# A change to a kernel

A Trainium2 kernel in Tile for eight cores. Each change is traced through the code before it is run; then its result is given, and at the end why.

## The inputs

From the reference program:

~~~python
kernel_name = 'mk_cond_seq_d1_seqx_r2_a3c5b6'
~~~

The reference program's inputs, by name, type and shape, before any split over the cores:

~~~text
x: bfloat16 [2, 2048, 576]
cond_1152: bfloat16 [2, 576]
L0_cond_w_mod: bfloat16 [576, 3456]
L0_cond_b_mod: bfloat16 [3456]
L0_cond_w_qkv: bfloat16 [576, 1728]
L0_cond_b_qkv: bfloat16 [1728]
L0_cond_g_q: bfloat16 [36]
L0_cond_g_k: bfloat16 [36]
L0_cond_w_proj: bfloat16 [576, 576]
L0_cond_b_proj: bfloat16 [576]
L0_cond_w1: bfloat16 [576, 2304]
L0_cond_b1: bfloat16 [2304]
L0_cond_w2: bfloat16 [2304, 576]
L0_cond_b2: bfloat16 [576]
~~~

## The kernel

This version passes the check below.

~~~python
import concourse.bass as bass
import concourse.tile as tile
from concourse import mybir
from concourse.kernels.custom_comms import mesh
from concourse.masks import make_identity
BF = mybir.dt.bfloat16
F32 = mybir.dt.float32
AF = mybir.ActivationFunctionType
ALU = mybir.AluOpType
AX = mybir.AxisListType
GROUP = [list(range(8))]
EPS = 1e-6
H = 576
NT = 16
NS = 9
def input_shard_spec():
    return {}
def kernel(tc, ins, outs):
    nc = tc.nc
    x = ins["x"]
    cond = ins["cond_1152"]
    w_mod, b_mod = ins["L0_cond_w_mod"], ins["L0_cond_b_mod"]
    w_qkv, b_qkv = ins["L0_cond_w_qkv"], ins["L0_cond_b_qkv"]
    g_q, g_k = ins["L0_cond_g_q"], ins["L0_cond_g_k"]
    w_proj, b_proj = ins["L0_cond_w_proj"], ins["L0_cond_b_proj"]
    w1, b1 = ins["L0_cond_w1"], ins["L0_cond_b1"]
    w2, b2 = ins["L0_cond_w2"], ins["L0_cond_b2"]
    out = outs[0]
    pid = nc.sync.partition_id()
    bq = pid // 4
    hg = pid & 3
    from collections import deque
    from contextlib import ExitStack
    es = ExitStack()
    cst = es.enter_context(tc.sbuf_pool(name="cst", bufs=1))
    wk = es.enter_context(tc.sbuf_pool(name="wk", bufs=2))
    pp1 = es.enter_context(tc.sbuf_pool(name="pp1", bufs=1))
    ov = es.enter_context(tc.sbuf_pool(name="ov", bufs=1))
    dr = es.enter_context(tc.tile_pool(name="dr", bufs=2, space=bass.MemoryType.DRAM))
    epool = es.enter_context(tc.sbuf_pool(name="ep", bufs=19))
    ps_s = es.enter_context(tc.psum_pool(name="ps_s", bufs=2))
    ps_av = es.enter_context(tc.psum_pool(name="ps_av", bufs=1))
    ps_bg = es.enter_context(tc.psum_pool(name="ps_bg", bufs=2))
    es.enter_context(tc.manual_schedule(engines={mybir.EngineType.PE, mybir.EngineType.Activation, mybir.EngineType.DVE}))
    def bg_f32(cols=512):
        return ps_bg.tile([128, cols], F32, name="bg")
    def bg_bf():
        return ps_bg.tile([128, 1024], BF, name="bg")
    nc.scalar.preload_act_table_set("natural_log_exp_and_others")
    c3 = cst.tile([3, H], BF, name="c3")
    nc.sync.dma_start(out=c3[0:2, :], in_=cond[:, :])
    nc.sync.dma_start(out=c3[2:3, :], in_=cond[bass.ds(bq, 1), :])
    wma = ov.tile([128, 5, 2 * H], BF, name="wma", offset=0)
    bmrow = cst.tile([1, 6 * H], BF, name="bmrow")
    nc.scalar.dma_start(out=wma[:, 0:4, :], in_=w_mod[0:512, 0 : 2 * H].rearrange("(k p) c -> p k c", p=128))
    nc.scalar.dma_start(out=wma[0:64, 4, :], in_=w_mod[512:576, 0 : 2 * H])
    nc.gpsimd.dma_start(out=bmrow[:, :], in_=b_mod[:].unsqueeze(0))
    xt = ov.tile([128, NT, H], BF, name="xt", offset=20736)
    xT = ov.tile([128, 5, 2048], BF, name="xT", offset=43776)
    def load_x(t0, t1):
        nc.sync.dma_start(
            out=xt[:, t0:t1, :],
            in_=x[bass.ds(bq, 1), t0 * 128 : t1 * 128, :].rearrange("o (t p) f -> p (o t) f", p=128),
        )
    def load_xT(a, b):
        for k in range(5):
            f0 = k * 128 if k < 4 else H - 128
            nc.sync.dma_start_transpose(
                out=xT[:, k, a:b], in_=x[bass.ds(bq, 1), a:b, f0 : f0 + 128].rearrange("o t f -> (o t) f")
            )
    wraw = ov.tile([128, 5, 432], BF, name="wraw", offset=11520)
    brow = cst.tile([1, 432], BF, name="brow")
    for part in range(3):
        cs = slice(part * 144, part * 144 + 144)
        src = bass.ds(hg * 144 + part * H, 144)
        nc.sync.dma_start(out=wraw[:, 0:4, cs], in_=w_qkv[0:512, src].rearrange("(k p) c -> p k c", p=128))
        nc.sync.dma_start(out=wraw[64:128, 4, cs], in_=w_qkv[512:576, src])
    load_x(0, 4)
    load_xT(0, 1024)
    nc.sync.dma_start(
        out=brow[:, :].rearrange("o (t c) -> o t c", t=3),
        in_=b_qkv[:].rearrange("(o t c) -> o t c", o=1, t=3)[:, :, bass.ds(hg * 144, 144)],
    )
    load_x(4, 8)
    load_xT(1024, 2048)
    load_x(8, 16)
    nc.gpsimd.memset(wraw[0:64, 4, :], 0.0)
    gg = cst.tile([128, 2], BF, name="gg")
    nc.gpsimd.memset(gg[:], 1.0)
    ident = cst.tile([128, 128], BF, name="ident")
    make_identity(nc, ident[:])
    ones = cst.tile([128, 128], BF, name="ones")
    nc.gpsimd.memset(ones[:], 1.0)
    mhalf = cst.tile([128, 16], F32, name="mhalf")
    nc.gpsimd.memset(mhalf[:], -0.5)
    vaug = cst.tile([128, NT, 4, 37], BF, name="vaug")
    nc.gpsimd.memset(vaug[:, :, :, 36:37], 1.0)
    qns = []
    for i in range(4):
        q = cst.tile([128, 2, 8, 64], BF, name=f"qn{i}")
        nc.gpsimd.memset(q[:], 0.0)
        nc.gpsimd.memset(q[:, :, 4:8, 36:37], 1.0)
        qns.append(q)
    for half in range(2):
        nc.gpsimd.dma_start(out=gg[half * 64 : half * 64 + 36, 0:1], in_=g_q[:].unsqueeze(1))
        nc.gpsimd.dma_start(out=gg[half * 64 : half * 64 + 36, 1:2], in_=g_k[:].unsqueeze(1))
    epsv = cst.tile([128, 1], F32, name="epsv")
    nc.gpsimd.memset(epsv[:], EPS)
    eps36 = cst.tile([128, 1], F32, name="eps36")
    nc.gpsimd.memset(eps36[:], 36.0 * EPS)
    gvec = cst.tile([128, 1], F32, name="gvec")
    nc.gpsimd.memset(gvec[:], 1.0)
    def rsqrt(t, src, eps):
        nc.scalar.activation(t, src, AF.Ln, bias=eps[:])
        nc.scalar.activation(t, t, AF.Exp, scale=-0.5)
    for half in range(2):
        sl = slice(half * 64, half * 64 + 36)
        nc.gpsimd.tensor_tensor(out=gvec[sl], in0=gg[sl, 0:1], in1=gg[sl, 1:2], op=ALU.mult)
        nc.gpsimd.tensor_scalar(out=gvec[sl], in0=gvec[sl], scalar1=6.0, scalar2=None, op0=ALU.mult)
    KP = [128, 128, 128, 128, 64]
    pc = bg_bf()
    for k in range(5):
        nc.tensor.transpose(pc[0 : KP[k], k * 4 : k * 4 + 3], c3[0:3, k * 128 : k * 128 + KP[k]], ident[0:3, 0:3])
    cT = cst.tile([128, 5, 4], F32, name="cT")
    eT = cst.tile([128, 5, 4], F32, name="eT")
    siluT = cst.tile([128, 5, 4], BF, name="siluT")
    siluM = cst.tile([128, 5, 128], BF, name="siluM")
    nc.vector.memset(cT[:], 0.0)
    nc.vector.tensor_copy(cT[:, 0:4, 0:3], pc[:, 0:16].rearrange("p (k j) -> p k j", j=4)[:, :, 0:3])
    nc.vector.tensor_copy(cT[0:64, 4, 0:3], pc[0:64, 16:19])
    nc.scalar.activation(eT[:], cT[:], AF.Exp, scale=-1.0)
    nc.vector.tensor_scalar(out=eT[:], in0=eT[:], scalar1=1.0, scalar2=None, op0=ALU.add)
    nc.vector.reciprocal(out=eT[:], in_=eT[:])
    nc.vector.tensor_tensor(out=siluT[:], in0=cT[:], in1=eT[:], op=ALU.mult)
    wc = cst.tile([128, 5, 432], BF, name="wc")
    wmean = cst.tile([128, 5, 8], F32, name="wmean")
    nc.vector.tensor_reduce(
        out=wmean[:], in_=wraw[:, :, 0:288].rearrange("p s (h d) -> p s h d", d=36), axis=AX.X, op=ALU.add
    )
    nc.vector.tensor_scalar(out=wmean[:], in0=wmean[:], scalar1=-1.0 / 36.0, scalar2=None, op0=ALU.mult)
    for s in range(5):
        nc.gpsimd.tensor_tensor(
            out=wc[:, s, 0:288].rearrange("p (h d) -> p h d", d=36),
            in0=wraw[:, s, 0:288].rearrange("p (h d) -> p h d", d=36),
            in1=wmean[:, s, :].unsqueeze(2).to_broadcast([128, 8, 36]),
            op=ALU.add,
        )
    nc.vector.tensor_copy(wc[:, :, 288:432], wraw[:, :, 288:432])
    rst = cst.tile([128, NT], F32, name="rst")
    smv = cst.tile([128, NT, 2], F32, name="smv")
    def stats(t0, t1):
        for t in range(t0, t1):
            st = wk.tile([128, 2, 6], F32, name="st")
            for hf in range(2):
                nc.vector.bn_stats(out=st[:, hf, :], in_=xt[:, t, hf * 288 : hf * 288 + 288])
            nc.vector.bn_aggr(out=smv[:, t, :], in_=st[:, :, :])
    def stats_r(t0, t1):
        rsqrt(rst[:, t0:t1], smv[:, t0:t1, 1], epsv)
    pm = bg_f32()
    def mod_col(v):
        for s in range(5):
            f0 = s * 128 if s < 4 else H - 128
            j = v * 5 + s
            ws = slice(v * H + f0, v * H + f0 + 128)
            for k in range(6):
                nc.tensor.matmul(
                    pm[:, j : j + 1],
                    lhsT=wma[0 : KP[k], k, ws] if k < 5 else bmrow[0:1, ws],
                    rhs=siluT[0 : KP[k], k, 2:3] if k < 5 else ones[0:1, 0:1],
                    start=(k == 0),
                    stop=(k == 5),
                    skip_group_check=True,
                )
    mod_col(1)
    mod_col(0)
    sc1 = cst.tile([128, 5], F32, name="sc1")
    shb = cst.tile([128, 5], F32, name="shb")
    ssM = cst.tile([128, 2, 5, 128], BF, name="ssM")
    stats(0, 4)
    stats_r(0, 4)
    nc.vector.tensor_scalar(out=sc1[:], in0=pm[:, 5:10], scalar1=1.0, scalar2=None, op0=ALU.add)
    nc.vector.tensor_copy(ssM[:, 0, :, :], sc1[:].unsqueeze(2).to_broadcast([128, 5, 128]))
    nc.vector.tensor_copy(shb[:], pm[:, 0:5])
    pcs = bg_f32()
    for s in range(5):
        nc.tensor.matmul(pcs[:, 0:432], lhsT=ssM[:, 0, s, :], rhs=wc[:, s, :], start=(s == 0), stop=(s == 4))
    ncs = cst.tile([128, 432], F32, name="ncs")
    nc.vector.tensor_copy(ssM[:, 1, :, :], shb[:].unsqueeze(2).to_broadcast([128, 5, 128]))
    nc.vector.tensor_scalar(out=ncs[:], in0=pcs[:, 0:432], scalar1=-1.0 / H, scalar2=None, op0=ALU.mult)
    pb = bg_f32()
    for s in range(5):
        nc.tensor.matmul(pb[:, 0:432], lhsT=ssM[:, 1, s, :], rhs=wc[:, s, :], start=(s == 0), stop=False)
    nc.tensor.matmul(pb[:, 0:432], lhsT=ones[0:1, :], rhs=brow[0:1, :], start=False, stop=True)
    wq = cst.tile([128, 5, 432], BF, name="wq")
    nc.gpsimd.memset(wq[0:64, 4, :], 0.0)
    for s in range(4):
        nc.vector.scalar_tensor_tensor(
            out=wq[:, s, :], in0=wc[:, s, :], scalar=sc1[:, s : s + 1], in1=ncs[:], op0=ALU.mult, op1=ALU.add
        )
    wsc = cst.tile([128, 432], F32, name="wsc")
    hi = slice(64, 128)
    nc.gpsimd.tensor_scalar(out=wsc[hi], in0=wc[hi, 4, :], scalar1=sc1[hi, 4:5], scalar2=None, op0=ALU.mult)
    nc.gpsimd.tensor_tensor(out=wq[hi, 4, :], in0=wsc[hi], in1=ncs[hi], op=ALU.add)
    bias = cst.tile([128, 432], F32, name="bias")
    bmean = cst.tile([128, 8], F32, name="bmean")
    nc.vector.tensor_copy(bias[:], pb[:, 0:432])
    nc.vector.tensor_reduce(
        out=bmean[:], in_=bias[:, 0:288].rearrange("p (h d) -> p h d", d=36), axis=AX.X, op=ALU.add
    )
    nc.vector.tensor_scalar(out=bmean[:], in0=bmean[:], scalar1=-1.0 / 36.0, scalar2=None, op0=ALU.mult)
    nc.vector.tensor_tensor(
        out=bias[:, 0:288].rearrange("p (h d) -> p h d", d=36),
        in0=bias[:, 0:288].rearrange("p (h d) -> p h d", d=36),
        in1=bmean[:].unsqueeze(2).to_broadcast([128, 8, 36]),
        op=ALU.add,
    )
    for b in range(2):
        nc.gpsimd.tensor_copy(
            siluM[:, :, b * 64 : b * 64 + 64], siluT[:, :, b : b + 1].to_broadcast([128, 5, 64])
        )
    qT = cst.tile([128, 2, 2048], BF, name="qT")
    kT = cst.tile([128, 2, 2048], BF, name="kT")
    qks, sss = {}, {}
    def qkv_a(m):
        qk = wk.tile([128, 2, 288], BF, name="qk", bufs=4)
        for u in range(2):
            t = 2 * m + u
            pq = bg_f32()
            for s in range(5):
                nc.tensor.matmul(
                    pq[:, 0:432],
                    lhsT=xT[:, s, t * 128 : t * 128 + 128],
                    rhs=wq[:, s, :],
                    start=(s == 0),
                    stop=(s == 4),
                )
            nc.vector.scalar_tensor_tensor(
                out=qk[:, u, :],
                in0=pq[:, 0:288],
                scalar=rst[:, t : t + 1],
                in1=bias[:, 0:288],
                op0=ALU.mult,
                op1=ALU.add,
            )
            nc.scalar.activation(
                vaug[:, t, :, 0:36],
                pq[:, 288:432].rearrange("p (h d) -> p h d", d=36),
                AF.Copy,
                scale=rst[:, t : t + 1],
            )
        sq = wk.tile([128, 2, 288], BF, name="sq")
        nc.gpsimd.tensor_tensor(out=sq[:], in0=qk[:], in1=qk[:], op=ALU.mult)
        qks[m] = (qk, sq)
    def qkv_b(m):
        qk, sq = qks[m]
        ss = wk.tile([128, 16], F32, name="ss")
        nc.vector.tensor_reduce(
            out=ss[:], in_=sq[:].rearrange("p u (h d) -> p (u h) d", d=36), axis=AX.X, op=ALU.add
        )
        rsqrt(ss[:], ss[:], eps36)
        sss[m] = ss
    def qkv_c(m):
        qk, sq = qks[m]
        nc.vector.tensor_tensor(
            out=qns[m % 4][:].rearrange("p u h e -> p (u h) e")[:, :, 0:36],
            in0=qk[:].rearrange("p u (h d) -> p (u h) d", d=36),
            in1=sss[m][:].unsqueeze(2).to_broadcast([128, 16, 36]),
            op=ALU.mult,
        )
    def qkt(m):
        qn = qns[m % 4]
        pt = bg_bf()
        for u in range(2):
            for g in range(4):
                nc.tensor.transpose(
                    pt[:, (g * 2 + u) * 128 : (g * 2 + u) * 128 + 128],
                    qn[:, u, 2 * g : 2 * g + 2, :].rearrange("p h e -> p (h e)"),
                    ident[:],
                )
        tok = slice(m * 256, m * 256 + 256)
        nc.vector.tensor_scalar(
            out=qT[:, :, tok],
            in0=pt[:, 0:512].rearrange("p (g t) -> p g t", g=2),
            scalar1=gvec[:],
            scalar2=None,
            op0=ALU.mult,
        )
        nc.scalar.activation(kT[:, :, tok], pt[:, 512:1024].rearrange("p (g t) -> p g t", g=2), AF.Copy)
    w1s = ov.tile([128, 10, 9 * 128], BF, name="w1s", offset=20736)
    w2s = ov.tile([128, 18, H], BF, name="w2s", offset=0)
    wps = cst.tile([72, 8, H], BF, name="wps")
    gm = {}
    def late_loads():
        nc.sync.dma_start(out=wps[:], in_=w_proj[:, :].rearrange("(k p) c -> p k c", p=72))
        nc.gpsimd.memset(w1s[:, 9, :], 0.0)
        for half in range(2):
            sl = slice(half * 64, half * 64 + 64)
            cs = slice(half * 1152, half * 1152 + 1152)
            nc.sync.dma_start(out=w1s[sl, 0:9, :], in_=w1[:, cs].rearrange("(s p) c -> p s c", p=64))
            nc.sync.dma_start(out=w1s[half * 64 : half * 64 + 1, 9, :], in_=b1[cs].unsqueeze(0))
        nc.sync.dma_start(out=w2s[:], in_=w2[:, :].rearrange("(k p) c -> p k c", p=128))
    wmb = {}
    def load_mod(v):
        wmb[v] = ov.tile([128, 5, H], BF, name=f"wmb{v}", offset=(v % 2) * 5760)
        nc.sync.dma_start(
            out=wmb[v][:, 0:4, :], in_=w_mod[0:512, v * H : v * H + H].rearrange("(k p) c -> p k c", p=128)
        )
        nc.sync.dma_start(out=wmb[v][0:64, 4, :], in_=w_mod[512:576, v * H : v * H + H])
    def mod_vec(v, n):
        if n == 0:
            gm[v] = cst.tile([128, H], F32, name=f"gm{v}")
        t = gm[v]
        p = bg_f32()
        ns = slice(n * 288, n * 288 + 288)
        for k in range(6):
            nc.tensor.matmul(
                p[:, 0:288],
                lhsT=siluM[0 : KP[k], k, :] if k < 5 else ones[0:1, :],
                rhs=wmb[v][0 : KP[k], k, ns] if k < 5 else bmrow[0:1, v * H + n * 288 : v * H + n * 288 + 288],
                start=(k == 0),
                stop=(k == 5),
            )
        nc.vector.tensor_scalar(
            out=t[:, ns], in0=p[:, 0:288], scalar1=1.0 if v == 4 else 0.0, scalar2=None, op0=ALU.add
        )
    gbp = cst.tile([128, H], F32, name="gbp")
    gb2 = cst.tile([128, H], F32, name="gb2")
    xr = {}
    def bias_vec(bvec, v, dst):
        bb = pp1.tile([128, H], BF, name="bb")
        nc.sync.dma_start(out=bb[:], in_=bvec[:].unsqueeze(0).to_broadcast([128, H]))
        nc.gpsimd.tensor_tensor(out=dst[:], in0=bb[:], in1=gm[v][:], op=ALU.mult)
    def emit_s(c, pair, kt):
        S = ps_s.tile([128, 2, 512], F32, name="S")
        for h in range(2):
            sl = slice(h * 64, h * 64 + 64)
            nc.tensor.matmul(
                S[:, h, :],
                lhsT=kT[sl, pair, kt * 128 : kt * 128 + 128],
                rhs=qT[sl, pair, c * 512 : c * 512 + 512],
                start=True,
                stop=True,
            )
        E = epool.tile([128, 2, 512], BF, name="E")
        nc.scalar.activation(E[:], S[:], AF.Exp)
        return E
    acc = {}
    def emit_av(c, pair, kt, E):
        if kt == 0:
            acc["a"] = ps_av.tile([128, 8, 37], F32, name="accA")
            acc["b"] = ps_av.tile([128, 8, 37], F32, name="accB")
        for h in range(2):
            for j in range(4):
                for half, key in ((0, "a"), (1, "b")):
                    sl = slice(half * 64, half * 64 + 64)
                    nc.tensor.matmul(
                        acc[key][:, h * 4 + j, :],
                        lhsT=E[sl, h, j * 128 : j * 128 + 128],
                        rhs=vaug[sl, kt, 2 * pair + h, :],
                        start=(kt == 0 and h == 0 and j == 0),
                        stop=(kt == NT - 1),
                        skip_group_check=True,
                    )
    O = {}
    def finish_unit(c, pair):
        if pair == 0:
            O[c] = wk.tile([128, 4, 4, 36], BF, name="O")
        t = wk.tile([128, 8, 37], F32, name="ot")
        r = wk.tile([128, 8], F32, name="orr")
        nc.vector.tensor_copy(t[:], acc["a"][:])
        nc.vector.tensor_tensor(out=t[:], in0=t[:], in1=acc["b"][:], op=ALU.add)
        nc.vector.reciprocal(out=r[:], in_=t[:, :, 36])
        nc.vector.tensor_tensor(
            out=t[:, :, 0:36], in0=t[:, :, 0:36], in1=r[:].unsqueeze(2).to_broadcast([128, 8, 36]), op=ALU.mult
        )
        nc.vector.tensor_tensor(
            out=O[c][:, :, 2 * pair : 2 * pair + 2, :].rearrange("p j h d -> p h j d"),
            in0=t[:, :, 0:36].rearrange("p (h j) d -> p h j d", h=2),
            in1=bias[:, 288 + pair * 72 : 288 + pair * 72 + 72]
            .rearrange("p (h d) -> p h d", h=2)
            .unsqueeze(2)
            .to_broadcast([128, 2, 4, 36]),
            op=ALU.add,
        )
    def exchange(c):
        rc = wk.tile([128, 4, 2, 72], BF, name="rc")
        if c < 2:
            nc.gpsimd.tensor_copy(rc[:, 0, 0, 0:20].rearrange("p (k t) -> p k t", k=5), xT[:, :, 511::512])
        mesh.tile_mesh_alltoall_device(
            tc,
            rc[:].rearrange("p j g d -> p (j g d)"),
            O[c][:].rearrange("p j h d -> p (j h d)"),
            "R (S a) f -> S (R a) f",
            replica_groups=GROUP,
        )
        return rc
    def load_res(c):
        xo = wk.tile([128, H], BF, name="xo")
        for b in range(2):
            nc.sync.dma_start(
                out=xo[b * 64 : b * 64 + 64, :],
                in_=x[b, c * 512 : (c + 1) * 512, :]
                .rearrange("(j s a) f -> s j a f", j=4, s=8)[bass.ds(pid, 1)]
                .rearrange("s j a f -> (s j) a f"),
            )
        r = wk.tile([128, H], F32, name="xr")
        nc.gpsimd.tensor_tensor(out=r[:], in0=xo[:], in1=gbp[:], op=ALU.add)
        xr[c] = r
    def post(c, rc):
        for _ in range(5):
            yield
        pt = bg_bf()
        for j in range(4):
            for g in range(2):
                nc.tensor.transpose(pt[0:72, (g * 4 + j) * 128 : (g * 4 + j) * 128 + 128], rc[:, j, g, :], ident[:])
        oT = pp1.tile([72, 2, 4, 2, 4, 16], BF, name="oT")
        for g in range(2):
            nc.vector.tensor_copy(
                oT[:, g, :, :, :, :].rearrange("p h b j a -> p j b h a"),
                pt[0:72, g * 512 : g * 512 + 512].rearrange("p (j b h a) -> p j b h a", j=4, b=2, h=4),
            )
        yield
        yield
        y = ov.tile([128, H], F32, name="y", offset=43776)
        pps = [bg_f32(), bg_f32()]
        for n in range(2):
            pp = pps[n]
            ns = slice(n * 288, n * 288 + 288)
            for i in range(8):
                nc.tensor.matmul(
                    pp[:, 0:288],
                    lhsT=oT[:, i % 2, i // 2, :, :, :].rearrange("p b j a -> p (b j a)"),
                    rhs=wps[:, i, ns],
                    start=(i == 0),
                    stop=(i == 7),
                )
                if i == 3:
                    yield
            nc.vector.tensor_tensor(out=y[:, ns], in0=pp[:, 0:288], in1=gm[2][:, ns], op=ALU.mult)
            yield
        nc.vector.tensor_tensor(out=y[:], in0=y[:], in1=xr[c][:], op=ALU.add)
        st = wk.tile([128, 2, 6], F32, name="st2")
        mv = wk.tile([128, 2], F32, name="mv2")
        rs = wk.tile([128, 1], F32, name="rs2")
        for hf in range(2):
            nc.vector.bn_stats(out=st[:, hf, :], in_=y[:, hf * 288 : hf * 288 + 288])
        nc.vector.bn_aggr(out=mv[:], in_=st[:])
        nc.gpsimd.tensor_scalar(out=rs[:], in0=mv[:, 1:2], scalar1=EPS, scalar2=None, op0=ALU.add)
        nc.gpsimd.tensor_tensor(out=rs[:], in0=rs[:], in1=mhalf[:, 0:1], op=ALU.pow)
        xm = ov.tile([128, H], F32, name="xm", offset=46080)
        xn = pp1.tile([128, H], BF, name="xn")
        nc.vector.scalar_tensor_tensor(
            out=xm[:], in0=y[:], scalar=mv[:, 0:1], in1=gm[4][:], op0=ALU.subtract, op1=ALU.mult
        )
        nc.vector.scalar_tensor_tensor(
            out=xn[:], in0=xm[:], scalar=rs[:], in1=gm[3][:], op0=ALU.mult, op1=ALU.add
        )
        yb = ov.tile([128, H], F32, name="yb", offset=48384)
        nc.gpsimd.tensor_tensor(out=yb[:], in0=y[:], in1=gb2[:], op=ALU.add)
        for _ in range(5):
            yield
        x2 = pp1.tile([128, NS, 128], BF, name="x2T")
        for lo, hi in ((0, 5), (5, 9)):
            px = bg_bf()
            for s in range(lo, hi):
                for u in range(2):
                    nc.tensor.transpose(
                        px[u * 64 : u * 64 + 64, (s - lo) * 128 : (s - lo) * 128 + 128],
                        xn[:, s * 64 : s * 64 + 64],
                        ident[:],
                    )
            nc.vector.tensor_copy(x2[:, lo:hi, :].rearrange("p s t -> p (s t)"), px[:, 0 : (hi - lo) * 128])
            yield
        yield
        hT = ov.tile([128, 2, 9, 128], BF, name="hT", offset=52992)
        hu = ov.tile([128, 2, 9, 128], BF, name="hu", offset=57600)
        ph = [bg_f32(), bg_f32()]
        def gelu_pre(f0, f1):
            h = hT[:, :, f0:f1, :]
            w = hu[:, :, f0:f1, :]
            nc.vector.tensor_tensor(out=w, in0=h, in1=h, op=ALU.mult)
            nc.vector.tensor_scalar(
                out=w, in0=w, scalar1=0.7978845608 * 0.044715, scalar2=0.7978845608, op0=ALU.mult, op1=ALU.add
            )
            nc.vector.tensor_tensor(out=w, in0=w, in1=h, op=ALU.mult)
        def gelu_act(f0, f1):
            w = hu[:, :, f0:f1, :]
            nc.scalar.activation(w, w, AF.Tanh)
        def gelu_post(f0, f1):
            h = hT[:, :, f0:f1, :]
            w = hu[:, :, f0:f1, :]
            nc.vector.tensor_scalar(out=w, in0=w, scalar1=0.5, scalar2=0.5, op0=ALU.mult, op1=ALU.add)
            nc.vector.tensor_tensor(out=h, in0=h, in1=w, op=ALU.mult)
        for f in range(9):
            q = f % 4
            for s in range(10):
                for u in range(2):
                    sl = slice(u * 64, u * 64 + 64)
                    nc.tensor.matmul(
                        ph[u][:, q * 128 : q * 128 + 128],
                        lhsT=w1s[sl, s, f * 128 : f * 128 + 128],
                        rhs=x2[sl, s, :] if s < 9 else ones[sl, :],
                        start=(s == 0),
                        stop=(s == 9),
                        skip_group_check=True,
                    )
            if f % 2 == 1 or f == 8:
                f0 = f - 1 if f < 8 else 8
                for u in range(2):
                    nc.vector.tensor_copy(
                        hT[:, u, f0 : f + 1, :].rearrange("p f t -> p (f t)"),
                        ph[u][:, (f0 % 4) * 128 : q * 128 + 128],
                    )
            yield
            if f == 4:
                gelu_pre(0, 4)
            if f == 6:
                gelu_act(0, 4)
            if f == 8:
                gelu_pre(4, 9)
                gelu_post(0, 4)
        z = ov.tile([128, H], F32, name="z", offset=50688)
        zo = pp1.tile([128, H], BF, name="zo")
        order = [u * 9 + f for f in range(9) for u in range(2)]
        for n in range(2):
            ns = slice(n * 288, n * 288 + 288)
            pz = [bg_f32(), bg_f32()]
            for i, f in enumerate(order):
                if n == 0 and i == 8:
                    yield
                    gelu_act(4, 9)
                    yield
                    yield
                    gelu_post(4, 9)
                    yield
                for u in range(2):
                    sl = slice(u * 64, u * 64 + 64)
                    nc.tensor.matmul(
                        pz[u][:, 0:288],
                        lhsT=hT[sl, f // 9, f % 9, :],
                        rhs=w2s[sl, f, ns],
                        start=(i == 0),
                        stop=(i == 17),
                    )
                if i % 4 == 3 or i == 17:
                    yield
            nc.vector.tensor_copy(z[:, ns], pz[0][:, 0:288])
            nc.vector.tensor_tensor(out=z[:, ns], in0=z[:, ns], in1=pz[1][:, 0:288], op=ALU.add)
            nc.gpsimd.tensor_tensor(out=z[:, ns], in0=z[:, ns], in1=gm[5][:, ns], op=ALU.mult)
            nc.gpsimd.tensor_tensor(out=zo[:, ns], in0=z[:, ns], in1=yb[:, ns], op=ALU.add)
        every = dr.tile([8, 128 * H], BF, name="every")
        mesh.tile_mesh_allgather_device(
            tc,
            every[:].rearrange("r (p f) -> (r p) f", f=H),
            zo[:],
            "R p f -> S (R p) f",
            replica_groups=GROUP,
        )
        for b in range(2):
            nc.sync.dma_start(
                out=out[b, c * 512 : (c + 1) * 512, :].rearrange("(j s a) f -> s j (a f)", j=4, s=8),
                in_=every[:, b * 64 * H : (b + 1) * 64 * H].rearrange("s (j e) -> s j e", j=4),
            )
    LAG = 2
    bgq = deque()
    avq = deque()
    held = []
    state = {"n": 0}
    def run_bg():
        while bgq:
            try:
                next(bgq[0])
                return
            except StopIteration:
                bgq.popleft()
    def drain_av(age, limit):
        k = 0
        while avq and k < limit and state["n"] - avq[0][0] >= age:
            _, c, pair, kt, E = avq.popleft()
            emit_av(c, pair, kt, E)
            k += 1
            if kt == NT - 1:
                finish_unit(c, pair)
                if pair == 1:
                    bgq.append(post(c, exchange(c)))
                    break
    def step(c, pair, kt, hold=False):
        E = emit_s(c, pair, kt)
        (held if hold else avq).append((state["n"], c, pair, kt, E))
        drain_av(LAG, 2)
        run_bg()
        state["n"] += 1
    qkv_a(0)
    qkv_a(1)
    qkv_b(0)
    stats(4, 8)
    stats_r(4, 8)
    qkv_c(0)
    qkv_a(2)
    qkv_b(1)
    qkt(0)
    qkv_c(1)
    qkv_a(3)
    qkv_b(2)
    qkt(1)
    stats(8, 16)
    stats_r(8, 16)
    def prep():
        load_mod(2)
        load_mod(3)
        yield
        yield
        mod_vec(2, 0)
        yield
        mod_vec(2, 1)
        load_mod(4)
        yield
        mod_vec(3, 0)
        yield
        mod_vec(3, 1)
        load_mod(5)
        bias_vec(b_proj, 2, gbp)
        yield
        yield
        mod_vec(4, 0)
        yield
        mod_vec(4, 1)
        late_loads()
        yield
        mod_vec(5, 0)
        yield
        mod_vec(5, 1)
        bias_vec(b2, 5, gb2)
        load_res(0)
        yield
    bgq.append(prep())
    for m in range(1, 8):
        kts = range(4) if m == 1 else (2 * m, 2 * m + 1)
        jobs = deque()
        if m + 1 < 8:
            jobs.append(lambda: qkv_c(m + 1))
        if m + 3 < 8:
            jobs.append(lambda: qkv_a(m + 3))
        if m + 1 < 8:
            jobs.append(lambda: qkt(m + 1))
        if m + 2 < 8:
            jobs.append(lambda: qkv_b(m + 2))
        for kt in kts:
            for pair in range(2):
                if jobs:
                    jobs.popleft()()
                step(0, pair, kt, hold=(pair == 1))
        while jobs:
            jobs.popleft()()
    avq.extend(held)
    for c in range(1, 4):
        load_res(c)
        for pair in range(2):
            for kt in range(NT):
                step(c, pair, kt)
    while avq:
        drain_av(0, 100)
    while bgq:
        run_bg()
    es.close()
~~~

## The check

Each version is built for the chip and then run in the instruction-level simulator with its race detector on. The run must end, and the outputs must be finite and agree with the reference within bounds. A version can fail by a data race, a semaphore race, a deadlock, NaN or inf, wrong values, a read of memory that it has not written, or a refusal by the build. The simulator fills memory that was never written with NaN and refuses most reads of bytes that still belong to an earlier tile. Tile gives a tile its slot at its first write; tiles of one tag take their slots in the order in which the code first writes them, while other ready work may be reordered; a deadlock over slots is found when the kernel is built.

## Change 1, to the kernel above

~~~diff
--- before.py
+++ after.py
@@ -37,11 +37,11 @@
     pp1 = es.enter_context(tc.sbuf_pool(name="pp1", bufs=1))
     ov = es.enter_context(tc.sbuf_pool(name="ov", bufs=1))
     dr = es.enter_context(tc.tile_pool(name="dr", bufs=2, space=bass.MemoryType.DRAM))
-    epool = es.enter_context(tc.sbuf_pool(name="ep", bufs=19))
+    epool = es.enter_context(tc.sbuf_pool(name="ep", bufs=18))
     ps_s = es.enter_context(tc.psum_pool(name="ps_s", bufs=2))
     ps_av = es.enter_context(tc.psum_pool(name="ps_av", bufs=1))
     ps_bg = es.enter_context(tc.psum_pool(name="ps_bg", bufs=2))
-    es.enter_context(tc.manual_schedule(engines={mybir.EngineType.PE, mybir.EngineType.Activation, mybir.EngineType.DVE}))
+    es.enter_context(tc.manual_schedule(engines={mybir.EngineType.PE, mybir.EngineType.Activation, mybir.EngineType.DVE, mybir.EngineType.Pool}))
     def bg_f32(cols=512):
         return ps_bg.tile([128, cols], F32, name="bg")
     def bg_bf():
@@ -52,9 +52,12 @@
     nc.sync.dma_start(out=c3[2:3, :], in_=cond[bass.ds(bq, 1), :])
     wma = ov.tile([128, 5, 2 * H], BF, name="wma", offset=0)
     bmrow = cst.tile([1, 6 * H], BF, name="bmrow")
-    nc.scalar.dma_start(out=wma[:, 0:4, :], in_=w_mod[0:512, 0 : 2 * H].rearrange("(k p) c -> p k c", p=128))
-    nc.scalar.dma_start(out=wma[0:64, 4, :], in_=w_mod[512:576, 0 : 2 * H])
     nc.gpsimd.dma_start(out=bmrow[:, :], in_=b_mod[:].unsqueeze(0))
+    def load_wma(eng, v):
+        vs = slice(v * H, v * H + H)
+        eng.dma_start(out=wma[:, 0:4, vs], in_=w_mod[0:512, vs].rearrange("(k p) c -> p k c", p=128))
+        eng.dma_start(out=wma[0:64, 4, vs], in_=w_mod[512:576, vs])
+    load_wma(nc.scalar, 1)
     xt = ov.tile([128, NT, H], BF, name="xt", offset=20736)
     xT = ov.tile([128, 5, 2048], BF, name="xT", offset=43776)
     def load_x(t0, t1):
@@ -75,6 +78,7 @@
         src = bass.ds(hg * 144 + part * H, 144)
         nc.sync.dma_start(out=wraw[:, 0:4, cs], in_=w_qkv[0:512, src].rearrange("(k p) c -> p k c", p=128))
         nc.sync.dma_start(out=wraw[64:128, 4, cs], in_=w_qkv[512:576, src])
+    load_wma(nc.sync, 0)
     load_x(0, 4)
     load_xT(0, 1024)
     nc.sync.dma_start(
@@ -93,14 +97,9 @@
     nc.gpsimd.memset(ones[:], 1.0)
     mhalf = cst.tile([128, 16], F32, name="mhalf")
     nc.gpsimd.memset(mhalf[:], -0.5)
-    vaug = cst.tile([128, NT, 4, 37], BF, name="vaug")
-    nc.gpsimd.memset(vaug[:, :, :, 36:37], 1.0)
+    vaug = cst.tile([128, NT, 4, 48], BF, name="vaug")
+    nc.gpsimd.memset(vaug[:, :, :, 36:48], 1.0)
     qns = []
-    for i in range(4):
-        q = cst.tile([128, 2, 8, 64], BF, name=f"qn{i}")
-        nc.gpsimd.memset(q[:], 0.0)
-        nc.gpsimd.memset(q[:, :, 4:8, 36:37], 1.0)
-        qns.append(q)
     for half in range(2):
         nc.gpsimd.dma_start(out=gg[half * 64 : half * 64 + 36, 0:1], in_=g_q[:].unsqueeze(1))
         nc.gpsimd.dma_start(out=gg[half * 64 : half * 64 + 36, 1:2], in_=g_k[:].unsqueeze(1))
@@ -110,13 +109,14 @@
     nc.gpsimd.memset(eps36[:], 36.0 * EPS)
     gvec = cst.tile([128, 1], F32, name="gvec")
     nc.gpsimd.memset(gvec[:], 1.0)
+    for i in range(4):
+        q = cst.tile([128, 2, 8, 64], BF, name=f"qn{i}")
+        nc.gpsimd.memset(q[:], 0.0)
+        nc.gpsimd.memset(q[:, :, 4:8, 36:37], 1.0)
+        qns.append(q)
     def rsqrt(t, src, eps):
         nc.scalar.activation(t, src, AF.Ln, bias=eps[:])
         nc.scalar.activation(t, t, AF.Exp, scale=-0.5)
-    for half in range(2):
-        sl = slice(half * 64, half * 64 + 36)
-        nc.gpsimd.tensor_tensor(out=gvec[sl], in0=gg[sl, 0:1], in1=gg[sl, 1:2], op=ALU.mult)
-        nc.gpsimd.tensor_scalar(out=gvec[sl], in0=gvec[sl], scalar1=6.0, scalar2=None, op0=ALU.mult)
     KP = [128, 128, 128, 128, 64]
     pc = bg_bf()
     for k in range(5):
@@ -139,13 +139,17 @@
     )
     nc.vector.tensor_scalar(out=wmean[:], in0=wmean[:], scalar1=-1.0 / 36.0, scalar2=None, op0=ALU.mult)
     for s in range(5):
-        nc.gpsimd.tensor_tensor(
+        (nc.vector if s < 3 else nc.gpsimd).tensor_tensor(
             out=wc[:, s, 0:288].rearrange("p (h d) -> p h d", d=36),
             in0=wraw[:, s, 0:288].rearrange("p (h d) -> p h d", d=36),
             in1=wmean[:, s, :].unsqueeze(2).to_broadcast([128, 8, 36]),
             op=ALU.add,
         )
-    nc.vector.tensor_copy(wc[:, :, 288:432], wraw[:, :, 288:432])
+    nc.scalar.activation(wc[:, :, 288:432], wraw[:, :, 288:432], AF.Copy)
+    for half in range(2):
+        sl = slice(half * 64, half * 64 + 36)
+        nc.gpsimd.tensor_tensor(out=gvec[sl], in0=gg[sl, 0:1], in1=gg[sl, 1:2], op=ALU.mult)
+        nc.gpsimd.tensor_scalar(out=gvec[sl], in0=gvec[sl], scalar1=6.0, scalar2=None, op0=ALU.mult)
     rst = cst.tile([128, NT], F32, name="rst")
     smv = cst.tile([128, NT, 2], F32, name="smv")
     def stats(t0, t1):
@@ -172,35 +176,36 @@
                     skip_group_check=True,
                 )
     mod_col(1)
-    mod_col(0)
     sc1 = cst.tile([128, 5], F32, name="sc1")
     shb = cst.tile([128, 5], F32, name="shb")
     ssM = cst.tile([128, 2, 5, 128], BF, name="ssM")
-    stats(0, 4)
-    stats_r(0, 4)
     nc.vector.tensor_scalar(out=sc1[:], in0=pm[:, 5:10], scalar1=1.0, scalar2=None, op0=ALU.add)
     nc.vector.tensor_copy(ssM[:, 0, :, :], sc1[:].unsqueeze(2).to_broadcast([128, 5, 128]))
-    nc.vector.tensor_copy(shb[:], pm[:, 0:5])
     pcs = bg_f32()
     for s in range(5):
         nc.tensor.matmul(pcs[:, 0:432], lhsT=ssM[:, 0, s, :], rhs=wc[:, s, :], start=(s == 0), stop=(s == 4))
+    mod_col(0)
+    stats(0, 2)
     ncs = cst.tile([128, 432], F32, name="ncs")
+    nc.vector.tensor_scalar(out=ncs[:], in0=pcs[:, 0:432], scalar1=-1.0 / H, scalar2=None, op0=ALU.mult)
+    wq = cst.tile([128, 5, 432], BF, name="wq")
+    nc.gpsimd.memset(wq[0:64, 4, :], 0.0)
+    wsc = cst.tile([128, 432], F32, name="wsc")
+    nc.gpsimd.tensor_scalar(out=wsc[:], in0=wc[:, 3, :], scalar1=sc1[:, 3:4], scalar2=None, op0=ALU.mult)
+    nc.gpsimd.tensor_tensor(out=wq[:, 3, :], in0=wsc[:], in1=ncs[:], op=ALU.add)
+    for s in (0, 1, 2, 4):
+        sl = slice(0, 128) if s < 4 else slice(64, 128)
+        nc.vector.scalar_tensor_tensor(
+            out=wq[sl, s, :], in0=wc[sl, s, :], scalar=sc1[sl, s : s + 1], in1=ncs[sl], op0=ALU.mult, op1=ALU.add
+        )
+    nc.vector.tensor_copy(shb[:], pm[:, 0:5])
     nc.vector.tensor_copy(ssM[:, 1, :, :], shb[:].unsqueeze(2).to_broadcast([128, 5, 128]))
-    nc.vector.tensor_scalar(out=ncs[:], in0=pcs[:, 0:432], scalar1=-1.0 / H, scalar2=None, op0=ALU.mult)
     pb = bg_f32()
     for s in range(5):
         nc.tensor.matmul(pb[:, 0:432], lhsT=ssM[:, 1, s, :], rhs=wc[:, s, :], start=(s == 0), stop=False)
     nc.tensor.matmul(pb[:, 0:432], lhsT=ones[0:1, :], rhs=brow[0:1, :], start=False, stop=True)
-    wq = cst.tile([128, 5, 432], BF, name="wq")
-    nc.gpsimd.memset(wq[0:64, 4, :], 0.0)
-    for s in range(4):
-        nc.vector.scalar_tensor_tensor(
-            out=wq[:, s, :], in0=wc[:, s, :], scalar=sc1[:, s : s + 1], in1=ncs[:], op0=ALU.mult, op1=ALU.add
-        )
-    wsc = cst.tile([128, 432], F32, name="wsc")
-    hi = slice(64, 128)
-    nc.gpsimd.tensor_scalar(out=wsc[hi], in0=wc[hi, 4, :], scalar1=sc1[hi, 4:5], scalar2=None, op0=ALU.mult)
-    nc.gpsimd.tensor_tensor(out=wq[hi, 4, :], in0=wsc[hi], in1=ncs[hi], op=ALU.add)
+    stats(2, 4)
+    stats_r(0, 4)
     bias = cst.tile([128, 432], F32, name="bias")
     bmean = cst.tile([128, 8], F32, name="bmean")
     nc.vector.tensor_copy(bias[:], pb[:, 0:432])
@@ -223,16 +228,17 @@
     qks, sss = {}, {}
     def qkv_a(m):
         qk = wk.tile([128, 2, 288], BF, name="qk", bufs=4)
+        early = ps_s.tile([128, 2, 512], F32, name="S") if m < 4 else None
         for u in range(2):
             t = 2 * m + u
-            pq = bg_f32()
-            for s in range(5):
+            pq = early[:, u, :] if m < 4 else bg_f32()[:]
+            for i, s in enumerate((0, 1, 2, 4, 3)):
                 nc.tensor.matmul(
                     pq[:, 0:432],
                     lhsT=xT[:, s, t * 128 : t * 128 + 128],
                     rhs=wq[:, s, :],
-                    start=(s == 0),
-                    stop=(s == 4),
+                    start=(i == 0),
+                    stop=(i == 4),
                 )
             nc.vector.scalar_tensor_tensor(
                 out=qk[:, u, :],
@@ -347,8 +353,8 @@
     acc = {}
     def emit_av(c, pair, kt, E):
         if kt == 0:
-            acc["a"] = ps_av.tile([128, 8, 37], F32, name="accA")
-            acc["b"] = ps_av.tile([128, 8, 37], F32, name="accB")
+            acc["a"] = ps_av.tile([128, 8, 48], F32, name="accA")
+            acc["b"] = ps_av.tile([128, 8, 48], F32, name="accB")
         for h in range(2):
             for j in range(4):
                 for half, key in ((0, "a"), (1, "b")):
@@ -367,8 +373,8 @@
             O[c] = wk.tile([128, 4, 4, 36], BF, name="O")
         t = wk.tile([128, 8, 37], F32, name="ot")
         r = wk.tile([128, 8], F32, name="orr")
-        nc.vector.tensor_copy(t[:], acc["a"][:])
-        nc.vector.tensor_tensor(out=t[:], in0=t[:], in1=acc["b"][:], op=ALU.add)
+        nc.vector.tensor_copy(t[:], acc["a"][:, :, 0:37])
+        nc.vector.tensor_tensor(out=t[:], in0=t[:], in1=acc["b"][:, :, 0:37], op=ALU.add)
         nc.vector.reciprocal(out=r[:], in_=t[:, :, 36])
         nc.vector.tensor_tensor(
             out=t[:, :, 0:36], in0=t[:, :, 0:36], in1=r[:].unsqueeze(2).to_broadcast([128, 8, 36]), op=ALU.mult
@@ -406,9 +412,11 @@
         r = wk.tile([128, H], F32, name="xr")
         nc.gpsimd.tensor_tensor(out=r[:], in0=xo[:], in1=gbp[:], op=ALU.add)
         xr[c] = r
-    def post(c, rc):
-        for _ in range(5):
-            yield
+    saved = {}
+    def post(c, rc, back):
+        z0, z1 = (back(0), back(1)) if back else (None, None)
+        yield from z0 if z0 else range(5)
+        yield
         pt = bg_bf()
         for j in range(4):
             for g in range(2):
@@ -422,9 +430,8 @@
         yield
         yield
         y = ov.tile([128, H], F32, name="y", offset=43776)
-        pps = [bg_f32(), bg_f32()]
         for n in range(2):
-            pp = pps[n]
+            pp = bg_f32()
             ns = slice(n * 288, n * 288 + 288)
             for i in range(8):
                 nc.tensor.matmul(
@@ -452,13 +459,17 @@
         nc.vector.scalar_tensor_tensor(
             out=xm[:], in0=y[:], scalar=mv[:, 0:1], in1=gm[4][:], op0=ALU.subtract, op1=ALU.mult
         )
+        if z1:
+            next(z1)
+            yield
+            next(z1)
+            yield
         nc.vector.scalar_tensor_tensor(
             out=xn[:], in0=xm[:], scalar=rs[:], in1=gm[3][:], op0=ALU.mult, op1=ALU.add
         )
+        yield from z1 if z1 else range(3)
         yb = ov.tile([128, H], F32, name="yb", offset=48384)
         nc.gpsimd.tensor_tensor(out=yb[:], in0=y[:], in1=gb2[:], op=ALU.add)
-        for _ in range(5):
-            yield
         x2 = pp1.tile([128, NS, 128], BF, name="x2T")
         for lo, hi in ((0, 5), (5, 9)):
             px = bg_bf()
@@ -471,10 +482,10 @@
                     )
             nc.vector.tensor_copy(x2[:, lo:hi, :].rearrange("p s t -> p (s t)"), px[:, 0 : (hi - lo) * 128])
             yield
-        yield
         hT = ov.tile([128, 2, 9, 128], BF, name="hT", offset=52992)
         hu = ov.tile([128, 2, 9, 128], BF, name="hu", offset=57600)
         ph = [bg_f32(), bg_f32()]
+        saved[c] = (hT, yb)
         def gelu_pre(f0, f1):
             h = hT[:, :, f0:f1, :]
             w = hu[:, :, f0:f1, :]
@@ -491,6 +502,7 @@
             w = hu[:, :, f0:f1, :]
             nc.vector.tensor_scalar(out=w, in0=w, scalar1=0.5, scalar2=0.5, op0=ALU.mult, op1=ALU.add)
             nc.vector.tensor_tensor(out=h, in0=h, in1=w, op=ALU.mult)
+        k = 0
         for f in range(9):
             q = f % 4
             for s in range(10):
@@ -504,6 +516,9 @@
                         stop=(s == 9),
                         skip_group_check=True,
                     )
+                k += 1
+                if k % 7 == 0:
+                    yield
             if f % 2 == 1 or f == 8:
                 f0 = f - 1 if f < 8 else 8
                 for u in range(2):
@@ -511,28 +526,27 @@
                         hT[:, u, f0 : f + 1, :].rearrange("p f t -> p (f t)"),
                         ph[u][:, (f0 % 4) * 128 : q * 128 + 128],
                     )
-            yield
-            if f == 4:
+            if f == 3:
                 gelu_pre(0, 4)
-            if f == 6:
+            if f == 5:
                 gelu_act(0, 4)
-            if f == 8:
-                gelu_pre(4, 9)
+            if f == 7:
                 gelu_post(0, 4)
+        gelu_pre(4, 9)
+        yield
+        yield
+        gelu_act(4, 9)
+        yield
+        gelu_post(4, 9)
+    def back(c):
+        hT, yb = saved[c]
         z = ov.tile([128, H], F32, name="z", offset=50688)
         zo = pp1.tile([128, H], BF, name="zo")
         order = [u * 9 + f for f in range(9) for u in range(2)]
-        for n in range(2):
+        def half(n):
             ns = slice(n * 288, n * 288 + 288)
             pz = [bg_f32(), bg_f32()]
             for i, f in enumerate(order):
-                if n == 0 and i == 8:
-                    yield
-                    gelu_act(4, 9)
-                    yield
-                    yield
-                    gelu_post(4, 9)
-                    yield
                 for u in range(2):
                     sl = slice(u * 64, u * 64 + 64)
                     nc.tensor.matmul(
@@ -542,25 +556,32 @@
                         start=(i == 0),
                         stop=(i == 17),
                     )
-                if i % 4 == 3 or i == 17:
+                if i % 4 == 3:
                     yield
             nc.vector.tensor_copy(z[:, ns], pz[0][:, 0:288])
             nc.vector.tensor_tensor(out=z[:, ns], in0=z[:, ns], in1=pz[1][:, 0:288], op=ALU.add)
             nc.gpsimd.tensor_tensor(out=z[:, ns], in0=z[:, ns], in1=gm[5][:, ns], op=ALU.mult)
             nc.gpsimd.tensor_tensor(out=zo[:, ns], in0=z[:, ns], in1=yb[:, ns], op=ALU.add)
-        every = dr.tile([8, 128 * H], BF, name="every")
-        mesh.tile_mesh_allgather_device(
-            tc,
-            every[:].rearrange("r (p f) -> (r p) f", f=H),
-            zo[:],
-            "R p f -> S (R p) f",
-            replica_groups=GROUP,
-        )
-        for b in range(2):
-            nc.sync.dma_start(
-                out=out[b, c * 512 : (c + 1) * 512, :].rearrange("(j s a) f -> s j (a f)", j=4, s=8),
-                in_=every[:, b * 64 * H : (b + 1) * 64 * H].rearrange("s (j e) -> s j e", j=4),
-            )
+            yield
+            if n == 1:
+                every = dr.tile([8, 128 * H], BF, name="every")
+                mesh.tile_mesh_allgather_device(
+                    tc,
+                    every[:].rearrange("r (p f) -> (r p) f", f=H),
+                    zo[:],
+                    "R p f -> S (R p) f",
+                    replica_groups=GROUP,
+                )
+                for b in range(2):
+                    nc.sync.dma_start(
+                        out=out[b, c * 512 : (c + 1) * 512, :].rearrange("(j s a) f -> s j (a f)", j=4, s=8),
+                        in_=every[:, b * 64 * H : (b + 1) * 64 * H].rearrange("s (j e) -> s j e", j=4),
+                    )
+        return half
+    def last(c):
+        half = back(c)
+        yield from half(0)
+        yield from half(1)
     LAG = 2
     bgq = deque()
     avq = deque()
@@ -582,8 +603,13 @@
             if kt == NT - 1:
                 finish_unit(c, pair)
                 if pair == 1:
-                    bgq.append(post(c, exchange(c)))
+                    rc = exchange(c)
+                    bgq.append(post_after(c, rc))
+                    if c == 3:
+                        bgq.append(last(3))
                     break
+    def post_after(c, rc):
+        yield from post(c, rc, back(c - 1) if c else None)
     def step(c, pair, kt, hold=False):
         E = emit_s(c, pair, kt)
         (held if hold else avq).append((state["n"], c, pair, kt, E))
@@ -592,8 +618,9 @@
         state["n"] += 1
     qkv_a(0)
     qkv_a(1)
+    stats(4, 6)
     qkv_b(0)
-    stats(4, 8)
+    stats(6, 8)
     stats_r(4, 8)
     qkv_c(0)
     qkv_a(2)
@@ -603,8 +630,6 @@
     qkv_a(3)
     qkv_b(2)
     qkt(1)
-    stats(8, 16)
-    stats_r(8, 16)
     def prep():
         load_mod(2)
         load_mod(3)
@@ -639,12 +664,18 @@
         jobs = deque()
         if m + 1 < 8:
             jobs.append(lambda: qkv_c(m + 1))
+        if m == 1:
+            jobs.append(lambda: stats(8, 10))
+            jobs.append(lambda: (stats(10, 12), stats_r(8, 12)))
         if m + 3 < 8:
             jobs.append(lambda: qkv_a(m + 3))
         if m + 1 < 8:
             jobs.append(lambda: qkt(m + 1))
         if m + 2 < 8:
             jobs.append(lambda: qkv_b(m + 2))
+        if m == 1:
+            jobs.append(lambda: stats(12, 14))
+            jobs.append(lambda: (stats(14, 16), stats_r(12, 16)))
         for kt in kts:
             for pair in range(2):
                 if jobs:
~~~

### Trace

1. Hunks in order.
- `ep` goes from 19 to 18 buffers; `manual_schedule` gains `EngineType.Pool`.
- `wma` is loaded in two column halves: v=1 on scalar, v=0 on sync.
- `vaug` is widened 37→48; the `qn` memsets and `gvec` move on Pool.
- `wc` is split over DVE/Pool, and its V columns go to ScalarE.
- `mod_col(0)`, `stats`, `ncs`, `wq`, `shb` and `pb` are reordered.
- `qkv_a` uses tag `S` for m<4 and k-order 0,1,2,4,3.
- `accA`/`accB` become 48 wide, read back as 0:37.
- `post` takes `back`; the second MLP matmul moves into `back(c).half(n)`, run inside the next chunk's `post`; `last(3)` ends the run.
- Stats for t=8..15 become jobs of m=1.

2. `ep` at 18. In chunk 0 every pair-1 E is held. At step 31 the held list has 16 entries and `avq` has the entry of step 30, so 17 are live. Step 32 emits one more: 18. `drain_av(LAG, 2)` then pops entry 30 and held 0, so step 33 starts at 16. It fits exactly; bytes fall by 2048 while `vaug` grows 16·4·11·2 = 1408, so space shrinks.

3. `wma` halves. `mod_col(1)` reads columns H..2H, written by `load_wma(nc.scalar, 1)`; `mod_col(0)` reads 0..H, written by `load_wma(nc.sync, 0)`. Every byte read is loaded, with rows 0:64 of k=4 matched by `KP[4]` = 64.

4. Does `mod_col(0)`, now after the read of `pm[:, 5:10]`, disturb `pm`? Its `start` clears bits over the bank, not data, and columns 5:10 were already taken into `sc1`. The Trainium skill, in its PSUM page, says a bank is shared by PE and DVE only under synchronisation; Tile orders same-bank pairs. `pb` comes as the fourth `bg` tile, after the `shb` copy has read `pm`, so its slot can be freed.

5. `wq`: s=3 goes through `wsc` on Pool, s=0,1,2 on DVE, s=4 rows 64:128 on DVE and rows 0:64 by memset. All five are written before `qkv_a(0)`. Pool operands are SBUF only (`ncs`, `sc1`, `wc`), so none meets the PSUM ban.

6. `early` tiles: [128,2,512] F32 is two banks, two buffers, four banks; two for `ps_av` and two for `bg` make eight. `a0`, `a1` take the slots, and `a2` waits for the evacuation of `a0`. `acc` is 8·48·4 = 1536 bytes, within one bank. `vaug[..., 36:48]` is set to 1.0, so no new column is unwritten.

7. Stats: `qkv_a(4)` is the fourth job of m=1, after `stats_r(8, 12)`. `qkv_a(6)` runs at m=3, after `stats_r(12, 16)`, the eighth job of m=1. The memset of `w1s` over `xt` sits in `late_loads`, reached at step 8, after job 8 at step 7; so this overlay follows its readers in the code.

8. Now Pool in code order, against the other overlays in `ov`. `xT` holds 43776 to 43776+20480 = 64256. `y` sits at 43776, `xm` at 46080, `yb` at 48384, `hT` at 52992. So `y` takes its place at its first write only once every accessor of `xT` is done. Who are the accessors? Its loads, the matmuls in `qkv_a`, the last at m=4, and also in `exchange`: `if c < 2: nc.gpsimd.tensor_copy(rc[:, 0, 0, 0:20]..., xT[:, :, 511::512])`. That includes c=1. Question: where does the c=1 copy stand relative to `y` of `post(0)`?

9. Steps by hand. Steps 32..63 are chunk 1. Step 32 drains entry 30 and held 0; steps 33..39 drain held 1..14; step 40 drains held 15, calls `exchange(0)` and appends `post_after(0, rc)`. Its first `next` is in step 40. It yields 5, 1, and 2 times, with 4 more yields through the two `n` trips. The first write of `y`, `nc.vector.tensor_tensor(out=y[:, ns], ...)`, is therefore issued at about step 49, and `bn_stats`, `mv` and the Pool lines `nc.gpsimd.tensor_scalar(out=rs[:], in0=mv[:, 1:2], ...)` at about step 52. Chunk 1, pair 1, kt 15 is emitted at step 63 and drained at step 65; only there does `exchange(1)` issue the second read of `xT`.

10. With Pool free, that copy needs only `xT` and an `rc` slot. `rc` has two buffers and only `rc(0)` comes first, so the copy can be moved ahead of `post(0)`, and `y` then gets its bytes. With `mybir.EngineType.Pool` in the manual set, Pool keeps code order, and the copy must follow `rs` of `post(0)`.

11. Follow the cycle. DVE's write of `y` in `post(0)` waits for the release of `xT`. That release waits for Pool's c=1 copy. The copy stands on Pool behind `tensor_scalar(out=rs...)`, which reads `mv`. `mv` comes from `bn_aggr`, over `bn_stats` of `y`, which waits for the write of `y`. DVE is also manual, so nothing after the `y` write can pass it, including `finish_unit(1, 1)`. No edge is optional; the cycle holds on every schedule.

12. Could `y` be first written elsewhere, or `rs` be off Pool? `y = ov.tile(..., offset=43776)` in `post` is the only one, and `mhalf` pow and `rs` both use `nc.gpsimd`. The chunk-0 copy alone, at step 40, precedes `y` and is harmless. The suspicion stays open: it is a failure.

13. Remaining places. `back(c - 1)` is evaluated at the first `next` of `post_after(c)`, after the previous `post` left the queue, so `saved[c-1]` exists. `last(3)` is lazy in the same way. `half` holds two `bg` tiles across yields, and `post` takes no `bg` until `z1` is exhausted. `yb` of the next chunk is written after `yield from z1`, past the last read of the old `yb`. For `xr`, `load_res(3)` at step 96 needs `post(1)`'s add, about step 84, so it is freed in order. The code inside the mesh calls is not printed; the verdict does not rest on it.

14. Weighing. Arithmetic, written bytes, banks and space hold up. The one fault is the slot cycle between `xT` and `y`, created by fixing Pool's order while `exchange(1)` still reads `xT` after `post(0)` has started. It is certain, and a cycle over slots is found when the kernel is built, before any simulation. The forecast is a deadlock.

Verdict before the run: it deadlocks (chance of passing: 4 in 100).

### Result

The version deadlocked.

~~~text
concourse.bass_interp.DeadlockException: Deadlock detected!
Tile y_1825 (needed by I-1864, InstTensorTensor from kernel.py::446) is waiting for a slot of tag 'offset=43776 bytes=2304 bufs=1 align_bytes=32' of pool 'ov' (bufs=1); live tiles on the bytes of that tag's free slots: xT_134.
If tiles on the same bytes must be live at the same time, give one of them other bytes, for example with offset= or a larger ring window.
Core 0, ins I-1918, InstTensorTensor from kernel.py::446 deadlocked waiting for instruction I-1864, InstTensorTensor from kernel.py::446 to start in instruction I-1918
Core 0, ins I-1940, InstTensorTensor from kernel.py::448 deadlocked waiting for instruction I-1918, InstTensorTensor from kernel.py::446 to complete in instruction I-1940
Core 0, ins I-1940, InstTensorTensor from kernel.py::448 deadlocked waiting for instruction I-1864, InstTensorTensor from kernel.py::446 to complete in instruction I-1940
Core 0, ins I-1944, InstBNStats from kernel.py::453 deadlocked waiting for instruction I-1940, InstTensorTensor from kernel.py::448 to complete in instruction I-1944
Core 0, ins I-1944, InstBNStats from kernel.py::453 deadlocked waiting for instruction I-1864, InstTensorTensor from kernel.py::446 to complete in instruction I-1944
Core 0, ins I-1945, InstBNStats from kernel.py::453 deadlocked waiting for instruction I-1940, InstTensorTensor from kernel.py::448 to complete in instruction I-1945
Core 0, ins I-1945, InstBNStats from kernel.py::453 deadlocked waiting for instruction I-1918, InstTensorTensor from kernel.py::446 to complete in instruction I-1945
Core 0, ins I-1945, InstBNStats from kernel.py::453 deadlocked waiting for instruction I-1944, InstBNStats from kernel.py::453 to start in instruction I-1945
Core 0, ins I-1946, InstBNStatsAggregate from kernel.py::454 deadlocked waiting for instruction I-1944, InstBNStats from kernel.py::453 to complete in instruction I-1946
Core 0, ins I-1946, InstBNStatsAggregate from kernels/tile_own_e408e56f
~~~

## Trying a fix

Steps 8 to 11 find it: `y_1825` at offset 43776 waits in I-1864 for `xT_134`, which the c=1 copy in `exchange` keeps live, behind `rs` in Pool's new fixed order. Making both `rc` copies in `exchange(0)` keeps their ordering role and ends `xT` before `y`.

~~~diff
--- before.py
+++ after.py
@@ -389,8 +389,13 @@
             op=ALU.add,
         )
+    rcs = {}
     def exchange(c):
-        rc = wk.tile([128, 4, 2, 72], BF, name="rc")
-        if c < 2:
-            nc.gpsimd.tensor_copy(rc[:, 0, 0, 0:20].rearrange("p (k t) -> p k t", k=5), xT[:, :, 511::512])
+        for i in {0: (0, 1), 1: ()}.get(c, (c,)):
+            rcs[i] = wk.tile([128, 4, 2, 72], BF, name="rc")
+            if i < 2:
+                nc.gpsimd.tensor_copy(
+                    rcs[i][:, 0, 0, 0:20].rearrange("p (k t) -> p k t", k=5), xT[:, :, 511::512]
+                )
+        rc = rcs[c]
         mesh.tile_mesh_alltoall_device(
             tc,
~~~

Both copies now stand at step 40, ahead of the first write of `y` near step 49, so Pool can release `xT`. The two `rc` buffers hold tiles 0 and 1; tile 2 comes at `exchange(2)`, after the transposes of `post(0)`. No space is added. The remaining risk is an unprinted wait inside the mesh calls that Pool's fixed order turns into a second cycle, or a race hidden by the deadlock. A pass is likely. Chance of passing: 82 in 100.

The patched version passed the check.

The run confirms that with both copies in `exchange(0)` the build orders all instructions and the check passes; the patched version was not run on a chip. The patch cures the fault for the check and keeps Pool in the manual set. It gives up only that the second `rc` buffer is held from step 40 on. The "ordering role" of the copies is a reading that neither the printed code nor this run shows.

## Why change 1 failed

The deciding rule is that `y` gets its bytes only after the last use of `xT`, the tile written earlier on them; the message shows the wait and the check's text places it at the first write. That an engine in the manual set keeps code order is how the trace reads `manual_schedule`, and the runs agree with it. Before the change Pool was left to the scheduler, so the c=1 copy could go early.

On a chip. The build stops while the instructions are being ordered, so no program exists and nothing reaches a chip.

The trace in hindsight. The forecast was right. Step 11 decided it, with step 9's counts: `y` at 49, `rs` at 52, the c=1 copy at 65, all of which recount. The printed chain confirms its DVE part; its Pool part rests on the code, and the patched version, which moves only the c=1 copy, bears it out.

Step 13 is false in "`post` takes no `bg` until `z1` is exhausted": with a `back`, `post` takes `pt` and two `pp` tiles after `z0` and before the first `next(z1)`. What holds is that it takes none while a half's two `pz` are live. No second fault showed. The result settles the open suspicion of step 12; the patched version passed with the lines of steps 2 to 7 unchanged.

To carry over. When an engine is added to the manual set, list its instructions that read or write a tile whose bytes a later tile reuses, and check that none stands in code order behind work that depends on that later tile's first write.
